# A change to a kernel

A Trainium2 kernel in raw Bass. Each change is traced through the code before it is run; then its result is given, and at the end why.

## The inputs

From the reference program:

~~~python
kernel_name = 'mk_xattn_seq_d1_seqx_r4_582dd6'
~~~

The reference program's inputs, by name, type and shape:

~~~text
x: float32 [8, 256, 1024]
ctx_4096: float32 [8, 256, 1024]
L0_xattn_Wq: float32 [1024, 1024]
L0_xattn_Aq: float32 [1024, 16]
L0_xattn_Bq: float32 [16, 1024]
L0_xattn_Wk: float32 [1024, 256]
L0_xattn_Ak: float32 [1024, 16]
L0_xattn_Bk: float32 [16, 256]
L0_xattn_Wv: float32 [1024, 256]
L0_xattn_Av: float32 [1024, 16]
L0_xattn_Bv: float32 [16, 256]
L0_xattn_Wo: float32 [1024, 1024]
L0_xattn_Ao: float32 [1024, 16]
L0_xattn_Bo: float32 [16, 1024]
~~~

## The kernel

This version passes the check below. Parts that the changes do not touch are left out, as marked.

~~~python
from contextlib import ExitStack
import concourse.bass as bass
from concourse import mybir
P = 128
NB = 8
S = 256
D = 1024
KT = D // P
HD = 32
NG = 8
GH = 4
KV = NG * HD
R = 4
LORA_SCALE = 2.0
SCORE_SCALE = float(HD) ** -0.5
SLOTS = 4 * NG
AHEAD = 4
RING = 4
M_ROWS = 8
TURN = 2
LORA_O_SLOTS = (5, 8, 9, 12, 13, 20, 21, 24, 25, 28, 29, 33)
SPLIT_SLOTS = ((3, 7, 8, 11), (3, 4, 7, 8))
LOW_SLOTS = (15, 17, 18, 19)
FIRST_SPLIT = (28, 31, 32, 33)
KM = 3 * HD + M_ROWS
FIRST = 3
GROUP_MM = 3 * KT
FILL = 9
DMA = 16
F32 = mybir.dt.float32
F32R = mybir.dt.float32r
ALU = mybir.AluOpType
ACT = mybir.ActivationFunctionType
AXIS = mybir.AxisListType.X
PROLOGUE = [("k", 0, 0), ("k", 1, 0), ("v", 0, 0), ("q", 0, 0), ("q", 1, 0), ("q", 2, 0),
            ("q", 3, 0), ("v", 1, 0)]
PRO_Q = 3
BODY = [("q", 4, 0), ("q", 5, 0), ("q", 6, 0), ("q", 7, 0), ("k", 0, 1), ("k", 1, 1),
        ("q", 0, 1), ("q", 1, 1), ("q", 2, 1), ("q", 3, 1), ("v", 0, 1), ("v", 1, 1)]
LAST = [g for g in BODY if g[2] == 0]
PRO = len(PROLOGUE)
PER = len(BODY)
SPLITS_PER = sum(g[0] != "v" for g in BODY)
SPLITS_PRO = sum(g[0] != "v" for g in PROLOGUE)
assert PER * GROUP_MM == SLOTS * FILL
FOLD_KV, FOLD_Q, FOLD_O = 0, KT, 3 * KT
FOLDS = 5 * KT
WARM_UP = 48
FOLD_SLOTS = (4, 5, 6, 8, 9, 10, 12, 13) + tuple(range(20, 28))
LAST_FILL = 6
OUT_SLOT = 16
OUT_STEPS = (2, 2, 2, 2, 5, 5, 6, 5, 5, 5, 5, 4, 5, 5, 5, 5, 4, 6, 6, 6, 6)
assert sum(OUT_STEPS) == 4 * GROUP_MM
OUT_ROWS = (23, 28, 33, 37)
EARLY, EARLY_FILL = 6, 7
W_RING = 6
def xattn(nc, xt, ct, xn, wq, wkv, wo, a4, b4kv, b4q, b4o, out):
    with ExitStack() as ctx:
        def sb(name, shape, dt):
            return ctx.enter_context(nc.sbuf_tensor(name, shape, dt))
        def sem(name):
            return ctx.enter_context(nc.semaphore(name))
        w_hl = [sb("w_hi", [P, KT, D], F32R), sb("w_lo", [P, KT, D], F32R)]
        wkv_hl = [sb("wkv_hi", [P, KT, 2 * KV], F32R), sb("wkv_lo", [P, KT, 2 * KV], F32R)]
        x_hl = [sb("x_hi", [P, KT, S], F32R), sb("x_lo", [P, KT, S], F32R)]
        c_hl = [sb("c_hi", [P, KT, S], F32R), sb("c_lo", [P, KT, S], F32R)]
        raw = sb("raw", [P, 4, 2 * S], F32)
        q_stage = sb("q_stage", [P, 2, 2, S], F32R)
        k_stage = sb("k_stage", [P, 2, 2, S], F32R)
        q_stack = sb("q_stack", [P, RING, GH, S], F32R)
        k_stack = sb("k_stack", [P, NG, S], F32R)
        v_new = sb("v_new", [P, 2, KV], F32)
        v_sb = sb("v_sb", [P, 2, KV], F32)
        stage = sb("stage", [P, 2 * D], F32)
        lora_o_sb = sb("lora_o", [P, 2, D], F32R)
        probs_t = sb("probs_t", [P, 2, 2, GH, S], F32)
        neg_max = sb("neg_max", [P, 2, 2 * GH], F32)
        max_parts = sb("max_parts", [P, 2, KM], F32)
        ones = sb("ones", [P, 2 * GH], F32)
        head_mask = sb("head_mask", [P, GH], F32)
        sums = sb("sums", [P, 2, 2 * GH], F32)
        turned_sb = sb("turned_sb", [KM, 2, S], F32)
        scales = sb("scales", [P, 2, S], F32)
        ctx_stage = sb("ctx_stage", [P, 2, S], F32)
        ident = sb("ident", [P, P], F32)
        half_ident = sb("half_ident", [P, P], F32)
        w_sum = sb("w_sum", [P, 2, 512], F32)
        pt_flat = probs_t[:].rearrange("p a b c d -> p (a b c d)")
        lora_kv_a = q_stack[:, 0:2].rearrange("p a b c -> p (a b c)")
# ... lines 90 to 101 left out
        banks = ctx.enter_context(nc.psum_tensor("banks", [P, 8, 512], F32))
        score_bank = [banks[:, i, :] for i in range(2)]
        st_bank = [banks[:, 2 + i, :] for i in range(2)]
        ctx_bank = banks[:, 4, 0:S]
        turned = banks[0:KM, 5, 0:S]
        proj_bank = [banks[:, 6 + i, :] for i in range(2)]
        q_dram = nc.dram_tensor("q_parts", [4, 2, P, S], F32, kind="Internal").ap()
        k_dram = nc.dram_tensor("k_parts", [2, 2, P, S], F32, kind="Internal").ap()
        r_dram = nc.dram_tensor("r_rows", [2, GH, S], F32, kind="Internal").ap()
        ctx_dram = nc.dram_tensor("context", [NB, NG, P, S], F32, kind="Internal").ap()
# ... lines 112 to 118 left out
        k_stacked = [sem(f"k_stacked{i}") for i in range(2)]
        ctx_stored = [sem(f"ctx_stored{i}") for i in range(2)]
        ctx_in = [sem(f"ctx_in{i}") for i in range(2)]
        rows_in = [sem(f"rows_in{i}") for i in range(2)]
# ... lines 123 to 132 left out
        fold_mm = sem("fold_mm")
        w_summed = sem("w_summed")
        w_hi_done = sem("w_hi_done")
        w_lo_dve = sem("w_lo_dve")
# ... lines 137 to 142 left out
        proj_hi = sem("proj_hi")
        proj_out = sem("proj_out")
        scores_mm = sem("scores_mm")
        max_done = sem("max_done")
# ... lines 147 to 162 left out
        o_hi_done = sem("o_hi_done")
        first_hi = sem("first_hi")
        first_lo = sem("first_lo")
        o_ready = sem("o_ready")
        o_mm = sem("o_mm")
        o_out = sem("o_out")
        block = ctx.enter_context(nc.Block())
        def split_number(i, n):
            return n * SPLITS_PER + (SPLITS_PRO + sum(g[0] != "v" for g in BODY[:i]))
        def end_slot(i, last=False):
            return FIRST + (GROUP_MM * (i + 1) - 1) // (LAST_FILL if last else FILL)
        def fold_tile(f):
            return divmod(f - FOLD_Q, 2) if f < FOLD_O else ((f - FOLD_O) % KT, (f - FOLD_O) // KT)
        def w_raw_of(f):
            return w_raw[f % W_RING] if f < FOLD_O else w_raw_o[f % 4 + 4 * (f >= FOLD_O + KT)]
        def stack_ready(engine, n):
            engine.wait_ge(lora_ready, n + 1)
            engine.wait_ge(lora_b_ready, 2 * n + 2)
        def w_landed(f):
            if f < FOLD_O:
                return w_in[f % W_RING], DMA * (f // W_RING + 1)
            return wo_in[f % 4], DMA * ((f - FOLD_O) // 4 + 1)
        def pe_adds(f):
            return f % 2 == 0 and f < FOLD_O
        def sums_to(f):
            return sum(not pe_adds(i) for i in range(f + 1))
        def adds_to(f):
            return sum(pe_adds(i) for i in range(f + 1))
        def sum_of(f):
            return w_sum[:, (sums_to(f) - 1) % 2, :]
        def lows_done(engine, f):
            engine.wait_ge(w_lo_dve, adds_to(f))
            if sums_to(f):
                engine.wait_ge(w_lo_pool, sums_to(f))
        def fold_bank(f):
            return banks[:, f % 4, :] if f < FOLD_O else proj_bank[f - FOLD_O not in (3, 4, 5)]
        def w_piece(f, part):
            if f < FOLD_Q:
                return wkv_hl[part][:, f, :]
            kt, half = fold_tile(f)
            if f >= FOLD_O:
                return wo_piece(part, kt, half)
            return w_hl[part][:, kt, 512 * half:512 * (half + 1)]
        def wo_piece(part, kt, half):
            return w_hl[part][:, kt, 512:1024] if half else wkv_hl[part][:, kt, :]
        def fold_chunks(s):
            return [FOLD_O + FOLD_SLOTS.index(s)] if s in FOLD_SLOTS else []
        def out_group(s):
            i = s - OUT_SLOT
            return range(sum(OUT_STEPS[:i]), sum(OUT_STEPS[:i + 1])) if 0 <= i < len(OUT_STEPS) else ()
        def first_out_bank(j):
            return proj_bank[j == 2]
        def lora_of(f):
            return lora_q if f < FOLD_O else lora_o
        def out_bank(i, qh, half):
            return banks[:, ((0, 6, 1, 7), (2, 3, 4, 5))[i][2 * qh + half], :]
        def need(engine, semaphore, value):
            if not isinstance(value, int) or value > 0:
                engine.wait_ge(semaphore, value)
        @block.sync
        def _(sp):
            def wait(semaphore, value):
                sp.wait_ge(semaphore, value)
                if not isinstance(value, int):
                    sp.sem_inc(sp_waits, 1)
            def load_inputs(src, b, j):
                sp.dma_start(raw[:, j, :], src[b, :, 2 * S * j:2 * S * (j + 1)]).then_inc(raw_in[j], DMA)
            def load_w(f):
                if f < FOLD_Q:
                    src = wkv[f]
                else:
                    kt, half = fold_tile(f)
                    src = (wq if f < FOLD_O else wo)[kt, :, 512 * half:512 * (half + 1)]
                before = f - (W_RING if f < FOLD_O else 4)
                if before >= (0 if f < FOLD_O else FOLD_O):
                    if pe_adds(before):
                        wait(fold_mm, before + 1)
                    else:
                        wait(w_summed, sums_to(before))
                sp.dma_start(w_raw_of(f), src).then_inc(w_landed(f)[0], DMA)
            def stack_q(g, fills_of_stage, st_before):
                wait(q_stored[g % 2], fills_of_stage * DMA)
                if not isinstance(st_before, int) or st_before > 0:
                    wait(st_mm, st_before)
                for r, part in enumerate((0, 1, 0)):
                    sp.dma_start(q_stack[HD * r:HD * (r + 1), g % RING].bitcast(F32),
                                 q_dram[g % 4, part].rearrange("(c p) n -> p c n", c=GH)).then_inc(q_stacked[g % RING], DMA)
            def load_ctx(v, i):
                parts = ctx_dram[v].rearrange("(a h) p n -> h p a n", h=2)
                for h in range(2):
                    sp.dma_start(ctx_raw[i][:, :, S * h:S * (h + 1)], parts[h]).then_inc(ctx_in[i], DMA)
            def send_q(g, count):
                wait(proj_out, count)
                sp.dma_start(q_dram[g % 4].rearrange("h p n -> p h n"),
                             q_stage[:, g % 2].bitcast(F32)).then_inc(q_stored[g % 2], DMA)
            def send_k(m, count):
                wait(proj_out, count)
                sp.dma_start(k_dram[m].rearrange("h p n -> p h n"),
                             k_stage[:, m].bitcast(F32)).then_inc(k_stored[m], DMA)
            def stack_k(m, fills, st_before):
                wait(k_stored[m], fills * DMA)
                if not isinstance(st_before, int) or st_before > 0:
                    wait(st_mm, st_before)
                for r, part in enumerate((0, 0, 1)):
                    sp.dma_start(k_stack[HD * r:HD * (r + 1), 4 * m:4 * m + 4].bitcast(F32),
                                 k_dram[m, part].rearrange("(c p) n -> p c n", c=4)).then_inc(k_stacked[m], DMA)
# ... lines 269 to 282 left out
            for j in range(4):
                wait(c_ready, j + 1)
                load_inputs(xt, 0, j)
            for f in range(FOLD_Q + 4, FOLD_Q + W_RING):
                load_w(f)
            for m in range(2):
                send_k(m, m + 1)
            for f in range(FOLD_Q + W_RING, FOLD_O):
                load_w(f)
            stack_ready(sp, 1)
# ... lines 293 to 301 left out
            for i in range(2):
                sp.sem_inc(ctx_stored[i], DMA)
                sp.sem_inc(r_spread[i], DMA)
            def body(b, first, last):
                unit0 = b * NG
                group0 = b * PER + PRO
                st0 = b * SLOTS
                fills = b * 4
                def store_ctx(g):
                    if first and g < 0:
                        return
                    wait(ctx_done, unit0 + (g + 1))
                    row = ctx_dram[b, g] if g >= 0 else ctx_dram[b - 1, g + NG]
                    sp.dma_start(row, ctx_stage[:, g % 2]).then_inc(ctx_stored[g % 2], DMA)
                def load_x(*chunks):
                    for j in chunks:
                        wait(c_ready, b * 4 + (j + 5))
                        load_inputs(xt, b + 1, j)
                def put_rows(g):
                    wait(turned_out, unit0 + (g + 2))
                    sp.dma_start(r_dram[g % 2], turned_sb[0:GH, (g + 1) % 2]).then_inc(r_stored[g % 2], DMA)
                def spread(g):
                    if first and g < 0:
                        return
                    wait(r_stored[g % 2], b * (4 * DMA) + DMA * (g // 2 + 1))
                    need(sp, ctx_done, unit0 + (g - 1))
                    sp.dma_start(scales[:, g % 2], r_dram[g % 2].unsqueeze(1).broadcast_to([GH, HD, S])
                                 ).then_inc(r_spread[g % 2], DMA)
                def send(i):
                    kind, g, _ = BODY[i] if not last else LAST[i]
                    if kind == "q":
                        send_q(g, group0 + (i + 1))
                    else:
                        send_k(g, group0 + (i + 1))
                pos = {g: i for i, g in enumerate(LAST if last else BODY)}
                if last:
                    last_body(b, fills, st0, put_rows, spread, store_ctx, lambda g: send(pos["q", g, 0]))
                    return
                spread(-1)
                store_ctx(-2)
# ... lines 342 to 383 left out
                spread(5)
                stack_q(1, fills + 5, st0 + 24)
                put_rows(6)
                send(pos["q", 3, 1])
                store_ctx(5)
                spread(6)
                stack_q(2, fills + 6, st0 + 28)
                put_rows(7)
                if b == NB - 2:
                    stack_ready(sp, 2)
                    for f in range(FOLD_O, FOLD_O + 4):
                        load_w(f)
            def load_context(b, *chunks):
                for j in chunks:
                    wait(x_ready, (b - 1) * 4 + (j + 1))
                    if b < NB:
                        load_inputs(ct, b, j)
                    else:
                        sp.dma_start(raw[:, j, :].rearrange("p (g n) -> p g n", g=2),
                                     ctx_dram[0, 2 * j:2 * j + 2].rearrange("g p n -> p g n")
                                     ).then_inc(raw_in[j], DMA)
            def last_body(b, fills, st0, put_rows, spread, store_ctx, send):
                def late_loads(*chunks):
                    for i in chunks:
                        load_w(FOLD_O + i)
                def first_loads(*chunks):
                    for j in chunks:
                        wait(c_ready, b * 4 + (j + 5))
                        load_w(FOLD_O + KT + j)
                spread(-1)
                store_ctx(-2)
                stack_q(3, fills + 2, st0)
                stack_k(1, b + 1, st0)
                late_loads(4, 5)
                put_rows(0)
                late_loads(6)
                store_ctx(-1)
                send(4)
                spread(0)
                stack_q(4, fills + 3, st0 + 4)
                late_loads(7)
                first_loads(0, 1)
                put_rows(1)
                first_loads(2)
                store_ctx(0)
                send(5)
                spread(1)
                stack_q(5, fills + 3, st0 + 8)
                first_loads(3)
                wait(w_summed, sums_to(FOLD_O + KT - 1))
                for h in range(2):
                    load_rows(0, h)
                put_rows(2)
                store_ctx(1)
                send(6)
                spread(2)
                for i in range(2):
                    wait(ctx_stored[i], DMA * (1 + 3 * NG // 2))
                stack_q(6, fills + 4, st0 + 12)
                load_ctx(1, 1)
                put_rows(3)
                store_ctx(2)
                send(7)
                spread(3)
                late_loads(12)
                stack_q(7, fills + 4, st0 + 16)
                late_loads(13)
                put_rows(4)
                late_loads(14)
                store_ctx(3)
                spread(4)
                late_loads(15)
                load_ctx(2, 0)
                put_rows(5)
                store_ctx(4)
                spread(5)
                put_rows(6)
                store_ctx(5)
                spread(6)
                store_first(0)
                put_rows(7)
                store_ctx(6)
                spread(7)
                store_first(1)
                store_ctx(7)
            def store_first(h):
                wait(o_out, 3 + h)
                sp.dma_start(out[0, P * h:P * (h + 1), :], x_rows[h]).then_inc(out_stored[h], DMA)
            def load_rows(v, h):
                sp.dma_start(x_rows[h], xn[v, P * h:P * (h + 1), :]).then_inc(rows_in[h], DMA)
            load_context(1, 0, 1, 2, 3)
            for b in range(NB):
                body(b, b == 0, b == NB - 1)
            for h in range(2):
                wait(out_stored[h], DMA * 2)
                load_rows(1, h)
            for i in range(2):
                wait(ctx_stored[i], DMA * (1 + NB * NG // 2))
            def out_batch(v):
                if v + 2 < NB:
                    wait(o_ready, v)
                    load_ctx(v + 2, v % 2)
                for h in range(2):
                    if v + 1 == NB and h == 1:
                        for half in range(2):
                            cols = slice(512 * half, 512 * (half + 1))
                            wait(o_out, v * 4 + (3 + half))
                            sp.dma_start(out[v, P:2 * P, cols], out_rows[h][:, cols]).then_inc(out_stored[h], DMA)
                        continue
                    wait(o_out, v * 4 + (2 * h + 2))
                    sp.dma_start(out[v, P * h:P * (h + 1), :], out_rows[h]).then_inc(out_stored[h], DMA)
                    if v + 1 < NB:
                        load_rows(v + 1, h)
            for v in range(1, NB):
                out_batch(v)
            for h in range(2):
                wait(out_stored[h], DMA * (NB + 1 + h))
        @block.gpsimd
        def _(pool):
# ... lines 503 to 508 left out
            def w_low(f):
                pool.wait_ge(w_hi_done, f + 1)
                nc.gpsimd.tensor_tensor(w_piece(f, 1), sum_of(f), w_piece(f, 0),
                                        ALU.subtract).then_inc(w_lo_pool, 1)
            def stack_b_lows(n, before, count):
                pool.wait_ge(lora_hi, n + 1)
                pool.wait_ge(before, count)
                _, b_raw, _, b_dst, _ = lora_stack[n]
                for i, rows in enumerate((slice(32, 64), slice(96, 128))):
                    nc.gpsimd.tensor_tensor(b_dst[rows], b_raw[rows], b_dst[rows],
                                            ALU.subtract).then_inc(lora_b_ready, 1)
                    pool.wait_ge(lora_b_ready, 2 * n + i + 1)
            stack_b_lows(0, ident_ready, 2)
            for f in range(1, FOLD_Q, 2):
                w_low(f)
            stack_b_lows(1, w_lo_pool, sums_to(FOLD_Q - 1))
            for f in range(FOLD_Q + 1, FOLD_O, 2):
                w_low(f)
            pool.wait_ge(w_lo_pool, sums_to(FOLD_O - 1))
            nc.gpsimd.memset(k_stack[3 * HD:KM].bitcast(F32), -1.0).then_inc(consts_ready, 1)
            pool.wait_ge(consts_ready, 1)
# ... lines 530 to 538 left out
            def input_high(parts, j, fills, hi_done, hi_count):
                hi = parts[0][:, 2 * j:2 * j + 2, :].rearrange("p a b -> p (a b)")
                pool.wait_ge(raw_in[j], fills * DMA)
                nc.gpsimd.tensor_tensor(hi, raw[:, j, :], ones[:, 0:1].broadcast_to([P, 2 * S]),
                                        ALU.mult).then_inc(hi_done, 1)
                pool.wait_ge(hi_done, hi_count)
            def next_high(b, j):
                input_high(x_hl, j, b * 2 + 4, x_hi_done, b * 4 + (j + 5))
            def input_split(parts, j, fills, hi_done, hi_count, ready):
                cols = [t[:, 2 * j:2 * j + 2, :].rearrange("p a b -> p (a b)") for t in parts]
                input_high(parts, j, fills, hi_done, hi_count)
                nc.gpsimd.tensor_tensor(cols[1], raw[:, j, :], cols[0], ALU.subtract).then_inc(ready, 1)
                pool.wait_ge(ready, hi_count)
# ... lines 552 to 562 left out
            def place_max(b, u, hp):
                rows, heads = slice(3 * HD, KM), slice(2 * hp, 2 * hp + 2)
                if hp == 0:
                    pool.wait_ge(turned_out, b * NG + (u + 1))
                nc.gpsimd.tensor_tensor(q_stack[rows, u % RING, heads],
                                        turned_sb[rows, u % 2].unsqueeze(1).broadcast_to([M_ROWS, 2, S]),
                                        head_mask[rows, heads].unsqueeze(2).broadcast_to([M_ROWS, 2, S]),
                                        ALU.mult).then_inc(max_placed, 1)
                pool.wait_ge(max_placed, b * (2 * NG) + (2 * u + hp + 1))
            def slot(b, s, first, last):
                u, c = divmod(s, 4)
                if s == 14 and not last:
                    pool.wait_ge(proj_mm, b * PER + (PRO + BODY.index(("q", 7, 0)) + 1))
                    next_high(b, 0)
                if last:
                    for f in fold_chunks(s - 1):
                        w_low(f)
                        pool.wait_ge(w_lo_pool, sums_to(f))
                if c == TURN and u >= 0 and not (last and u >= NG):
                    for hp in range(2):
                        place_max(b, u, hp)
                if s in SPLIT_SLOTS[last]:
                    j = SPLIT_SLOTS[last].index(s)
                    if j == 0:
                        pool.wait_ge(proj_mm, b * PER + PRO)
                    input_split(c_hl, j, b * 2 + 3, c_hi_done, b * 4 + (j + 5), c_ready)
                if s == 5:
                    pool.wait_ge(proj_out, b * PER + PRO)
                    need(pool, ctx_mm, b * NG)
                    nc.gpsimd.tensor_tensor(v_sb[:], v_new[:], ones[:, 0:2].unsqueeze(2).broadcast_to([P, 2, KV]), ALU.mult).then_inc(v_moved, 1)
                    pool.wait_ge(v_moved, b + 1)
                if 14 < s < 18 and not last:
                    next_high(b, s - 14)
            for s in range(FIRST + SLOTS):
# ... lines 597 to 600 left out
            for s in range(FIRST, SLOTS + 2):
                slot(NB - 1, s, False, True)
                if s in FIRST_SPLIT:
                    first_split(FIRST_SPLIT.index(s))
        @block.scalar
        def _(act):
            def high(parts, j, done, fills):
                act.wait_ge(raw_in[j], fills * DMA)
                nc.scalar.activation(parts[0][:, 2 * j:2 * j + 2, :].rearrange("p a b -> p (a b)"),
                                     raw[:, j, :], ACT.Copy).then_inc(done, 1)
            def w_high(f):
                if pe_adds(f):
                    act.wait_ge(fold_mm, f + 1)
                    nc.scalar.activation(w_piece(f, 0), fold_bank(f), ACT.Copy,
                                         scale=LORA_SCALE).then_inc(w_hi_done, 1)
                else:
                    act.wait_ge(w_summed, sums_to(f))
                    nc.scalar.activation(w_piece(f, 0), sum_of(f), ACT.Copy).then_inc(w_hi_done, 1)
            def proj_high(kind, i, bank, group_id, stored):
                act.wait_ge(proj_mm, group_id + 1)
                if kind == "q":
                    if stored is not None:
                        act.wait_ge(q_stored[i % 2], stored)
                    nc.scalar.activation(q_stage[:, i % 2, 0, :], proj_bank[bank][:, 0:S],
                                         ACT.Copy).then_inc(proj_hi, 1)
                else:
                    if stored is not None:
                        act.wait_ge(k_stored[i], stored)
                    nc.scalar.activation(k_stage[:, i, 0, :], proj_bank[bank][:, 0:S],
                                         ACT.Copy, scale=-SCORE_SCALE).then_inc(proj_hi, 1)
            def exps(b, s):
# ... lines 632 to 641 left out
            def exp_turned(b, u, j):
                t, hp = divmod(j, 2)
                act.wait_ge(st_mm, b * SLOTS + (4 * u + j + 1))
                if j == 0:
                    need(act, ctx_mm, b * NG + (u - 1))
                nc.scalar.activation(
                    probs_t[:, u % 2, t, 2 * hp:2 * hp + 2, :].rearrange("p a b -> p (a b)"),
                    st_bank[j % 2], ACT.Exp, scale=-1.0).then_inc(st_exp, 1)
            def build_stack(n):
                a_raw, _, a_dst, _, loads = lora_stack[n]
                half = a_raw.shape[1] // 2
                act.wait_ge(lora_in[n], DMA * loads)
                nc.scalar.activation(a_dst[:, half:], a_raw[:, half:], ACT.Copy).then_inc(lora_hi_act, 1)
            build_stack(0)
            for j in range(2):
                high(c_hl, j, c_hi_done, 1)
            for f in range(FOLD_O):
                if f == FOLD_Q:
                    build_stack(1)
# ... lines 661 to 669 left out
            def proj_highs(b, s, last):
                for i, (kind, gi, nxt) in enumerate(LAST if last else BODY):
                    if end_slot(i, last) + 1 == s and kind != "v":
                        fills = b * 4 + (4 * nxt + gi // 2) if kind == "q" else b + 1
                        proj_high(kind, gi, i % 2, b * PER + (PRO + i), fills * DMA)
            def slot(b, s, first, last):
                u, c = divmod(s, 4)
                if last:
                    proj_highs(b, s, last)
                if not (first and u < 1) and not (last and u > NG):
                    exp_turned(b, u - 1, c)
                if not last and (s > FIRST or s == FIRST and not first):
                    proj_highs(b, s, last)
                if s + AHEAD > 0 and not (last and s + AHEAD - 1 >= SLOTS):
                    exps(b, s + AHEAD - 1)
                if first and s == 0:
# ... lines 686 to 688 left out
                if last:
                    for f in fold_chunks(s):
                        w_high(f)
            for s in range(-AHEAD, FIRST + SLOTS):
# ... lines 693 to 698 left out
            def o_high(v):
                act.wait_ge(ctx_in[v % 2], (v + 1) // 2 * 2 * DMA)
                act.wait_ge(o_mm, 4 * (v - 1))
                nc.scalar.activation(o_parts[v % 2][0][:].rearrange("p (a b) n -> p a (b n)", b=2), ctx_raw[v % 2],
                                     ACT.Copy).then_inc(o_hi_done, 1)
# ... lines 704 to 706 left out
        def _(dve):
            def build_stack(n):
                a_raw, b_raw, a_dst, b_dst, loads = lora_stack[n]
                half = a_raw.shape[1] // 2
                dve.wait_ge(lora_in[n], DMA * loads)
                nc.vector.tensor_copy(b_dst, b_raw).then_inc(lora_hi, 1)
                nc.vector.tensor_copy(a_dst[:, 0:half], a_raw[:, 0:half]).then_inc(lora_hi_a, 1)
                dve.wait_ge(lora_hi_a, n + 1)
                dve.wait_ge(lora_hi_act, n + 1)
                nc.vector.tensor_tensor(a_dst[64:128], a_raw[64:128], a_dst[64:128],
                                        ALU.subtract).then_inc(lora_ready, 1)
            def build_stack_o(step):
                a_raw, b_raw, a_dst, b_dst, loads = lora_stack[2]
                if step == 0:
                    dve.wait_ge(lora_in[2], DMA * loads)
                if step < 6:
                    raw_part, part, i = ((b_raw, b_dst, step) if step < 4 else (a_raw, a_dst, step - 4))
                    cols = slice(256 * i, 256 * (i + 1))
                    nc.vector.tensor_copy(part[:, cols], raw_part[:, cols]).then_inc(lora_o_part, 1)
                else:
                    kind, i = divmod(step - 6, 2)
                    rows = (slice(32, 64), slice(96, 128), slice(64, 128))[kind]
                    raw_part, part = (b_raw, b_dst) if kind < 2 else (a_raw, a_dst)
                    cols = slice(512 * i, 512 * (i + 1))
                    dve.wait_ge(lora_o_part, 6)
                    dve.wait_ge(lora_hi_act, 3)
                    nc.vector.tensor_tensor(part[rows, cols], raw_part[rows, cols], part[rows, cols], ALU.subtract
                                            ).then_inc((lora_ready if kind == 2 else lora_b_ready) if i else lora_o_part, 1)
            def w_total(f):
                dve.wait_ge(fold_mm, f + 1)
                dve.wait_ge(*w_landed(f))
                if sums_to(f) > 2:
                    dve.wait_ge(w_lo_pool, sums_to(f) - 2)
                nc.vector.scalar_tensor_tensor(
                    out=sum_of(f), in0=fold_bank(f), scalar=LORA_SCALE, in1=w_raw_of(f),
                    op0=ALU.mult, op1=ALU.add).then_inc(w_summed, 1)
            def w_low(f):
                dve.wait_ge(w_hi_done, f + 1)
                nc.vector.scalar_tensor_tensor(
                    out=w_piece(f, 1), in0=fold_bank(f), scalar=LORA_SCALE, in1=w_piece(f, 0),
                    op0=ALU.mult, op1=ALU.subtract).then_inc(w_lo_dve, 1)
            def proj_low(kind, i, bank, group_id, splits, moves):
                src = proj_bank[bank][:, 0:S]
                if kind == "v":
                    dve.wait_ge(proj_mm, group_id + 1)
                    need(dve, v_moved, moves)
                    nc.vector.tensor_copy(v_new[:, i, :], src).then_inc(proj_out, 1)
                elif kind == "k":
                    dve.wait_ge(proj_hi, splits)
                    nc.vector.scalar_tensor_tensor(
                        out=k_stage[:, i, 1, :], in0=src, scalar=-SCORE_SCALE, in1=k_stage[:, i, 0, :],
                        op0=ALU.mult, op1=ALU.subtract).then_inc(proj_out, 1)
                else:
                    dve.wait_ge(proj_hi, splits)
                    nc.vector.tensor_tensor(q_stage[:, i % 2, 1, :], src, q_stage[:, i % 2, 0, :],
                                            ALU.subtract).then_inc(proj_out, 1)
            def row_max(b, s):
                u, c = divmod(s, 4)
                dve.wait_ge(scores_mm, b * SLOTS + (s + 1))
                nc.vector.tensor_reduce(out=neg_max[:, u % 2, 2 * c:2 * c + 2],
                                        in_=score_bank[c % 2].rearrange("p (h t) -> p h t", h=2),
                                        axis=AXIS, op=ALU.min).then_inc(max_done, 1)
            def split_max(b, u):
                both = neg_max[:, u % 2, :].rearrange("p (a h) -> p a h", a=2)
                hi, lo = (max_parts[:, :, 3 * HD + GH * i:3 * HD + GH * (i + 1)] for i in range(2))
                dve.wait_ge(max_done, b * SLOTS + (4 * u + 4))
                need(dve, max_turned, b * NG + u)
                nc.vector.tensor_copy(hi.bitcast(F32R), both).then_inc(max_hi, 1)
                dve.wait_ge(max_hi, b * NG + (u + 1))
                nc.vector.tensor_tensor(lo, both, hi, ALU.subtract).then_inc(max_split, 1)
            def reciprocal(b, u):
                dve.wait_ge(exp_done, b * SLOTS + (4 * u + 4))
                dve.wait_ge(max_turned, b * NG + (u + 1))
                nc.vector.reciprocal(max_parts[:, :, 0:GH],
                                     sums[:, u % 2, :].rearrange("p (a h) -> p a h", a=2)).then_inc(rsum_done, 1)
            def copy_turned(b, u):
                dve.wait_ge(max_turned, b * NG + (u + 1))
                need(dve, max_placed, b * (2 * NG) + 2 * (u - 1))
                need(dve, r_stored[(u + 1) % 2], b * (4 * DMA) + DMA * ((u - 3) // 2 + 1))
                nc.vector.tensor_copy(turned_sb[:, u % 2, :], turned).then_inc(turned_out, 1)
            def normalize(b, u):
                dve.wait_ge(r_spread[u % 2], b * (4 * DMA) + DMA * (u // 2 + 2))
                dve.wait_ge(ctx_mm, b * NG + (u + 1))
                dve.wait_ge(ctx_stored[u % 2], b * (4 * DMA) + DMA * (u // 2 + 1))
                nc.vector.tensor_tensor(ctx_stage[:, u % 2, :], ctx_bank, scales[:, u % 2, :],
                                        ALU.mult).then_inc(ctx_done, 1)
            def input_low(parts, j, hi_done, ready, count):
                cols = [t[:, 2 * j:2 * j + 2, :].rearrange("p a b -> p (a b)") for t in parts]
                dve.wait_ge(hi_done, count)
                nc.vector.tensor_tensor(cols[1], raw[:, j, :], cols[0], ALU.subtract).then_inc(ready, 1)
            build_stack(0)
            for f in range(0, FOLD_O, 2):
                if f == FOLD_Q:
                    build_stack(1)
# ... lines 801 to 804 left out
                if f == 0:
                    for j in range(2):
                        input_low(c_hl, j, c_hi_done, c_ready, j + 1)
                w_total(f + 1)
                w_low(f)
                if f < 4:
                    input_low(c_hl, 2 + f // 2, c_hi_done, c_ready, 3 + f // 2)
                if f == FOLD_Q:
                    proj_low("v", 0, 0, PRO_Q - 1, None, 0)
            for g in range(EARLY - PRO_Q):
                proj_low("q", g, (g + PRO_Q) % 2, g + PRO_Q, 3 + g, None)
            dve.wait_ge(consts_ready, 4)
            def proj_lows(b, s, last):
                for i, (kind, gi, nxt) in enumerate(LAST if last else BODY):
                    if end_slot(i, last) + 1 == s:
                        proj_low(kind, gi, i % 2, b * PER + (PRO + i),
                                 split_number(i + 1, b) if kind != "v" and not last else
                                 b * SPLITS_PER + (SPLITS_PRO + i + 1),
                                 b + 1)
            def first_rows(j):
                half, qh = divmod(j, 2)
                cols = slice(512 * half, 512 * (half + 1))
                dve.wait_ge(rows_in[qh], DMA)
                dve.wait_ge(o_mm, j + 1)
                nc.vector.tensor_tensor(x_rows[qh][:, cols], first_out_bank(j), x_rows[qh][:, cols],
                                        ALU.add).then_inc(o_out, 1)
            def slot(b, s, first, last):
                u, c = divmod(s, 4)
                if last:
                    if s in OUT_ROWS:
                        first_rows(OUT_ROWS.index(s))
                if s + AHEAD > 0 and not (last and s + AHEAD - 1 >= SLOTS):
                    row_max(b, s + AHEAD - 1)
                here = u >= 0 and not (last and u >= NG)
                if c == 0 and here:
                    split_max(b, u)
                if c == TURN and u >= 0 and not (last and u > NG):
                    copy_turned(b, u)
                if c == 3 and here:
                    reciprocal(b, u)
                if c == 3 and not (first and u < 2):
                    normalize(b, u - 2)
                if first and s == 0:
                    proj_low("q", 3, EARLY % 2, EARLY, 6, None)
                if s < FIRST:
                    return
                if s == FIRST:
                    proj_low("v", 1, 1, b * PER + (PRO - 1), None, b)
                if first and s in LORA_O_SLOTS:
                    build_stack_o(LORA_O_SLOTS.index(s))
                if last:
                    for f in fold_chunks(s):
                        w_total(f)
                proj_lows(b, s, last)
                if not last:
                    if s in LOW_SLOTS:
                        j = LOW_SLOTS.index(s)
                        input_low(x_hl, j, x_hi_done, x_ready, b * 4 + (j + 5))
            for s in range(-AHEAD, FIRST + SLOTS):
                slot(0, s, True, False)
            with dve.Fori(1, NB - 1) as b:
                for s in range(FIRST, FIRST + SLOTS):
                    slot(b, s, False, False)
            for s in range(FIRST, SLOTS + 8):
                slot(NB - 1, s, False, True)
            for h in range(2):
                dve.sem_inc(out_stored[h], DMA)
            def o_low(v):
                i = v % 2
                dve.wait_ge(o_hi_done, v - 1)
                hi, lo = (t[:].rearrange("p (a b) n -> p a (b n)", b=2) for t in o_parts[i])
                nc.vector.tensor_tensor(lo, ctx_raw[i], hi, ALU.subtract).then_inc(o_ready, 1)
            def rows_out(v, i):
                for h in range(2):
                    dve.wait_ge(rows_in[h], v * DMA + DMA)
                    dve.wait_ge(out_stored[h], v * DMA + DMA)
                    for half in range(2):
                        dve.wait_ge(o_mm, v * 4 + (2 * h + half + 1))
                        cols = slice(512 * half, 512 * (half + 1))
                        nc.vector.tensor_tensor(out_rows[h][:, cols], out_bank(i, h, half),
                                                x_rows[h][:, cols], ALU.add).then_inc(o_out, 1)
            dve.wait_ge(o_ready, 1)
            for v in range(1, NB):
                if v + 1 < NB:
                    o_low(v + 1)
                rows_out(v, v % 2)
        @block.tensor
        def _(pe):
            def fold_mms(f):
                before = f - (4 if f < FOLD_O else 1)
                if before >= (0 if f < FOLD_O else FOLD_O):
                    if pe_adds(before):
                        pe.wait_ge(w_lo_dve, adds_to(before))
                    else:
                        pe.wait_ge(w_summed, sums_to(before))
                bank = fold_bank(f)
                if pe_adds(f):
                    pe.wait_ge(*w_landed(f))
                if f < FOLD_Q:
                    pieces = [(slice(KV * i, KV * (i + 1)), lora_kv_a[:, D * i + P * f:D * i + P * (f + 1)],
                               lora_kv_b[:, KV * i:KV * (i + 1)]) for i in range(2)]
                else:
                    kt, half = fold_tile(f)
                    lora_a, lora_b = lora_of(f)
                    pieces = [(slice(0, 512), lora_a[:, P * kt:P * (kt + 1)],
                               lora_b[:, 512 * half:512 * (half + 1)])]
                for cols, a, b in pieces:
                    if pe_adds(f):
                        nc.tensor.matmul(bank[:, cols], half_ident[:], w_raw_of(f)[:, cols],
                                         start=True, stop=False)
                    last = nc.tensor.matmul(bank[:, cols], a, b, start=not pe_adds(f), stop=True)
                last.then_inc(fold_mm, 1)
            def group_step(kind, i, bank, k):
                kt, product = divmod(k, 3)
                w_part, t_part = ((0, 0), (0, 1), (1, 0))[product]
                if kind == "q":
                    lhs, rhs = w_hl[w_part][:, kt, P * i:P * (i + 1)], x_hl[t_part][:, kt, :]
                elif kind == "k":
                    lhs, rhs = wkv_hl[w_part][:, kt, P * i:P * (i + 1)], c_hl[t_part][:, kt, :]
                else:
                    lhs, rhs = c_hl[t_part][:, kt, P * i:P * (i + 1)], wkv_hl[w_part][:, kt, KV:2 * KV]
                mm = nc.tensor.matmul(proj_bank[bank][:, 0:S], lhs, rhs, start=(k == 0),
                                      stop=(k == GROUP_MM - 1))
                if k == GROUP_MM - 1:
                    mm.then_inc(proj_mm, 1)
            def inputs_ready(kind, i, k, batches):
                if i == 0 and kind in "qk" and k % 6 == 0:
                    pe.wait_ge(x_ready if kind == "q" else c_ready, batches * 4 + (k // 6 + 1))
# ... lines 933 to 944 left out
            def stacks_ready(b, g):
                pe.wait_ge(q_stacked[g % RING], b * (6 * DMA) + 3 * DMA * (g // RING + 1))
                if g % 4 == 0:
                    pe.wait_ge(k_stacked[g // 4], b * (3 * DMA) + 3 * DMA)
            def turn_max(b, u, drained):
                if not drained:
                    pe.wait_ge(max_split, b * NG + (u + 1))
                need(pe, rsum_done, b * NG + u)
                need(pe, turned_out, b * NG + u)
                for qh in range(2):
                    last = nc.tensor.transpose(turned[:, P * qh:P * (qh + 1)], max_parts[:, qh, :], ident[:])
                last.then_inc(max_turned, 1)
            def scores_t(b, u, j):
                t, hp = divmod(j, 2)
                if j < 2:
                    pe.wait_ge(max_placed, b * (2 * NG) + (2 * u + j + 1))
                need(pe, st_exp, b * SLOTS + (4 * u + j - 1))
                nc.tensor.matmul(
                    st_bank[j % 2], k_stack[0:KM, u % NG, P * t:P * (t + 1)],
                    q_stack[0:KM, u % RING, 2 * hp:2 * hp + 2, :].rearrange("p a b -> p (a b)"),
                    start=True, stop=True).then_inc(st_mm, 1)
# ... lines 966 to 978 left out
            def out_step(i, bank, qh, half, k):
                kt, product = divmod(k, 3)
                w_part, t_part = ((0, 0), (0, 1), (1, 0))[product]
                mm = nc.tensor.matmul(
                    bank, o_parts[i][t_part][:, kt, P * qh:P * (qh + 1)],
                    wo_piece(w_part, kt, half),
                    start=(k == 0), stop=(k == GROUP_MM - 1))
                if k == GROUP_MM - 1:
                    mm.then_inc(o_mm, 1)
            pe.wait_ge(ident_ready, 1)
            with pe.Fori(0, WARM_UP // 8) as _:
                for _ in range(8):
                    nc.tensor.transpose(proj_bank[0][:, 0:P], ident[:], ident[:])
            pe.wait_ge(ident_ready, 2)
            stack_ready(pe, 0)
            for f in range(FOLD_Q):
                fold_mms(f)
            for j, (kind, i, _) in enumerate(PROLOGUE):
                if j == PRO_Q:
                    stack_ready(pe, 1)
                    for f in range(FOLD_Q, FOLD_O):
                        fold_mms(f)
                if j == EARLY:
                    break
                if j >= 2:
                    pe.wait_ge(proj_out, j - 1)
                for k in range(GROUP_MM):
                    inputs_ready(kind, i, k, 0)
                    if j == 0 and k % 3 == 0:
                        lows_done(pe, k // 3)
                    if j == PRO_Q and k % 3 == 0:
                        lows_done(pe, FOLD_Q + 2 * (k // 3) + 1)
                    group_step(kind, i, j % 2, k)
            pe.wait_ge(consts_ready, 4)
            def slot(b, s, first, last):
                u, c = divmod(s, 4)
                if last:
                    for f in fold_chunks(s):
                        if f == FOLD_O:
                            stack_ready(pe, 2)
                        if f - FOLD_O in (0, 3, 6, 8):
                            pe.wait_ge(proj_out, b * PER + (PRO + (0, 3, 6, 8).index(f - FOLD_O) + (f == FOLD_O + KT)))
                        fold_mms(f)
                if c == TURN and u >= 0 and not (last and u > NG):
                    turn_max(b, u, last and u >= NG)
                if not (first and u < 1) and not (last and u > NG):
                    scores_t(b, u - 1, c)
                if s < FIRST:
                    lo = EARLY_FILL * (s + AHEAD)
                    groups, todo = PROLOGUE[EARLY:], range(lo, lo + EARLY_FILL)
                else:
                    fill = LAST_FILL if last else FILL
                    lo = fill * (s - FIRST)
                    groups, todo = LAST if last else BODY, range(lo, lo + fill)
                for k in todo:
                    j, step = divmod(k, GROUP_MM)
                    if j >= len(groups):
                        break
                    kind, i, nx = groups[j]
                    if step == 0:
                        pe.wait_ge(proj_out, EARLY + j - 1 if s < FIRST else
                                   b * PER + (PRO + j - 1))
                        if last and j >= 1:
                            pe.wait_ge(w_summed, sums_to(FOLD_O + (2, 5, 7)[j - 1]))
                    if nx:
                        inputs_ready(kind, i, step, b + 1)
                    group_step(kind, i, j % 2, step)
                if last:
                    for step in out_group(s):
                        j, k = divmod(step, GROUP_MM)
                        half, qh = divmod(j, 2)
                        if step == 0:
                            pe.wait_ge(c_ready, 4 * NB + 4)
                            pe.wait_ge(proj_out, b * PER + (PRO + 3))
                        if k == 0 and j == 1:
                            pe.wait_ge(o_out, 1)
                        if k == 0 and j == 2:
                            pe.wait_ge(w_summed, sums_to(FOLDS - 1))
                        if k == 0 and j == 3:
                            pe.wait_ge(o_out, 2)
                        if qh == 0 and k % 3 == 0:
                            lows_done(pe, FOLD_O + KT * half + k // 3)
                        out_step(0, first_out_bank(j), qh, half, k)
                if c == 0 and not (first and u < 2):
                    context(b, u - 2)
                if not (last and s + AHEAD >= SLOTS):
                    scores(b, s + AHEAD)
            for s in range(-AHEAD, FIRST + SLOTS):
                slot(0, s, True, False)
            with pe.Fori(1, NB - 1) as b:
                for s in range(FIRST, FIRST + SLOTS):
                    slot(b, s, False, False)
            for s in range(FIRST, SLOTS + 5):
                slot(NB - 1, s, False, True)
            def out_batch(v, i, first):
                pe.wait_ge(o_ready, v)
                for qh in range(2):
                    if first and qh:
                        pe.wait_ge(ctx_done, NB * NG)
                    for half in range(2):
                        if not first:
                            pe.wait_ge(o_out, v * 4 + (2 * qh + half - 7))
                        for k in range(GROUP_MM):
                            out_step(i, out_bank(i, qh, half), qh, half, k)
            out_batch(1, 1, True)
            pe.wait_ge(o_out, 4)
            with pe.Fori(1, NB // 2) as pair:
                for i in range(2):
                    out_batch(pair * 2 + i, i, False)
def kernel(**inputs):
# ... lines 1089 to 1091 left out
    def w(name):
        return np.asarray(inputs["L0_xattn_" + name])
    def by_columns(a):
        a = np.asarray(a).transpose(0, 2, 1).reshape(NB, KT, P, S)
        return a.transpose(0, 2, 1, 3).reshape(NB, P, KT * S)
    def stacked(a):
        t = np.zeros((R, P // R, a.shape[1]), a.dtype)
        t[:, :a.shape[0]] = a
        return t.reshape(P, a.shape[1])
    x = np.asarray(inputs["x"])
    arrays = {
        "xt": by_columns(x),
        "ct": by_columns(inputs["ctx_4096"]),
        "xn": x,
        "wq": w("Wq").reshape(KT, P, D),
        "wkv": np.concatenate([w("Wk"), w("Wv")], axis=1).reshape(KT, P, 2 * KV),
        "wo": w("Wo").reshape(KT, P, D),
        "a4": np.stack([stacked(w(n).T) for n in ("Ak", "Av", "Aq", "Ao")]),
        "b4kv": stacked(np.concatenate([w("Bk"), w("Bv")], axis=1)),
# ... lines 1111 to 1116 left out
    args = [nc.dram_tensor(n, a.shape, mybir.dt.from_np(a.dtype), kind="ExternalInput").ap()
            for n, a in arrays.items()]
    out = nc.dram_tensor("out", (NB, S, D), F32, kind="ExternalOutput").ap()
    xattn(nc, *args, out)
    r = run_bass_kernel_spmd(nc, [arrays], core_ids=[0])
    return r.results[0]["out"]
~~~

## The check

Each version is built for the chip and then run in the instruction-level simulator with its race detector on. The run must end, and the outputs must be finite and agree with the reference within bounds. A version can fail by a data race, a semaphore race, a deadlock, NaN or inf, wrong values, a read of memory that it has not written, or a refusal by the build. The simulator fills memory that was never written with NaN and refuses most reads of bytes that still belong to an earlier tile.

## Change 1, to the kernel above

~~~diff
--- before.py
+++ after.py
@@ -46,12 +46,12 @@
 FOLD_KV, FOLD_Q, FOLD_O = 0, KT, 3 * KT
 FOLDS = 5 * KT
 WARM_UP = 48
-FOLD_SLOTS = (4, 5, 6, 8, 9, 10, 12, 13) + tuple(range(20, 28))
+FOLD_SLOTS = (4, 5, 8, 9, 12, 13, 16, 17) + tuple(range(20, 28))
 LAST_FILL = 6
-OUT_SLOT = 16
-OUT_STEPS = (2, 2, 2, 2, 5, 5, 6, 5, 5, 5, 5, 4, 5, 5, 5, 5, 4, 6, 6, 6, 6)
+OUT_SLOT = 18
+OUT_STEPS = (2, 2, 5, 5, 5, 5, 5, 5, 5, 5, 4, 6, 6, 6, 6, 6, 6, 6, 6)
 assert sum(OUT_STEPS) == 4 * GROUP_MM
-OUT_ROWS = (23, 28, 33, 37)
+OUT_ROWS = (24, 29, 33, 37)
 EARLY, EARLY_FILL = 6, 7
 W_RING = 6
 def xattn(nc, xt, ct, xn, wq, wkv, wo, a4, b4kv, b4q, b4o, out):
@@ -195,7 +195,7 @@
             if sums_to(f):
                 engine.wait_ge(w_lo_pool, sums_to(f))
         def fold_bank(f):
-            return banks[:, f % 4, :] if f < FOLD_O else proj_bank[f - FOLD_O not in (3, 4, 5)]
+            return banks[:, f % 4, :] if f < FOLD_O else proj_bank[f - FOLD_O not in (2, 3, 6, 7)]
         def w_piece(f, part):
             if f < FOLD_Q:
                 return wkv_hl[part][:, f, :]
@@ -840,6 +840,9 @@
                     split_max(b, u)
                 if c == TURN and u >= 0 and not (last and u > NG):
                     copy_turned(b, u)
+                if last:
+                    for f in fold_chunks(s):
+                        w_total(f)
                 if c == 3 and here:
                     reciprocal(b, u)
                 if c == 3 and not (first and u < 2):
@@ -852,9 +855,6 @@
                     proj_low("v", 1, 1, b * PER + (PRO - 1), None, b)
                 if first and s in LORA_O_SLOTS:
                     build_stack_o(LORA_O_SLOTS.index(s))
-                if last:
-                    for f in fold_chunks(s):
-                        w_total(f)
                 proj_lows(b, s, last)
                 if not last:
                     if s in LOW_SLOTS:
@@ -1016,8 +1016,8 @@
                     for f in fold_chunks(s):
                         if f == FOLD_O:
                             stack_ready(pe, 2)
-                        if f - FOLD_O in (0, 3, 6, 8):
-                            pe.wait_ge(proj_out, b * PER + (PRO + (0, 3, 6, 8).index(f - FOLD_O) + (f == FOLD_O + KT)))
+                        if f - FOLD_O in (0, 2, 4, 6, 8):
+                            pe.wait_ge(proj_out, b * PER + (PRO + (f - FOLD_O) // 2))
                         fold_mms(f)
                 if c == TURN and u >= 0 and not (last and u > NG):
                     turn_max(b, u, last and u >= NG)
@@ -1039,7 +1039,7 @@
                         pe.wait_ge(proj_out, EARLY + j - 1 if s < FIRST else
                                    b * PER + (PRO + j - 1))
                         if last and j >= 1:
-                            pe.wait_ge(w_summed, sums_to(FOLD_O + (2, 5, 7)[j - 1]))
+                            pe.wait_ge(w_summed, sums_to(FOLD_O + 2 * j - 1))
                     if nx:
                         inputs_ready(kind, i, step, b + 1)
                     group_step(kind, i, j % 2, step)
@@ -1049,7 +1049,7 @@
                         half, qh = divmod(j, 2)
                         if step == 0:
                             pe.wait_ge(c_ready, 4 * NB + 4)
-                            pe.wait_ge(proj_out, b * PER + (PRO + 3))
+                            pe.wait_ge(w_summed, sums_to(FOLD_O + KT - 1))
                         if k == 0 and j == 1:
                             pe.wait_ge(o_out, 1)
                         if k == 0 and j == 2:
~~~

### Trace

1. The hunks in order.
 - Constants: `FOLD_SLOTS` puts output-weight folds 0..7 at slots 4,5,8,9,12,13,16,17, with folds 8..15 still at 20..27. `OUT_SLOT` is 18, with new `OUT_STEPS` and `OUT_ROWS`.
 - `fold_bank`: for f-FOLD_O in (2,3,6,7) the tile is `proj_bank[0]`, otherwise `proj_bank[1]`.
 - DVE `slot`: `w_total` moves ahead of `reciprocal` and `normalize`.
 - PE folds: `proj_out` waits before folds 0,2,4,6,8.
 - PE groups: wait on `w_summed` to fold 2j-1.
 - PE out group, step 0: the `proj_out` wait for PRO+3 becomes `w_summed` to fold 7.

2. Constants. `OUT_STEPS` is 2,2, eight 5s, 4, eight 6s: 4+40+4+48 = 96 = 4*24, so the assert holds. It has 19 entries, slots 18..36, and PE runs `range(FIRST, SLOTS + 5)`, up to 36. Running totals: 24 at the end of slot 23, 48 at slot 28, 72 at slot 32, 96 at slot 36. Each group therefore starts on a slot boundary (24, 29, 33). `OUT_ROWS` 24, 29, 33, 37 each come one slot after a group ends, and DVE runs to slot 39.

3. Q groups of the last batch. With `LAST_FILL` 6 each takes four slots: q4 in 3..6 (bank 0), q5 in 7..10 (bank 1), q6 in 11..14 (bank 0), q7 in 15..18 (bank 1). `end_slot` + 1 gives drains at 7, 11, 15, 19. Folds 0,1 at 4,5 use bank 1 beside q4. Folds 2,3 at 8,9 use bank 0 beside q5. Folds 4,5 at 12,13 use bank 1 beside q6. Folds 6,7 at 16,17 use bank 0 beside q7. No fold shares a bank with an open accumulation group. That matters because `start` clears the written bits of the whole bank over the touched quadrants, as the Trainium skill's PSUM page states.

4. Can a fold overwrite an undrained projection? Fold 0 waits `proj_out` at b*PER+PRO, which covers the last v group in bank 1. Fold 2 waits PRO+1 (q4 out of bank 0), fold 4 PRO+2 (q5 out of bank 1), fold 6 PRO+3 (q6 out of bank 0), fold 8 PRO+4 (q7 out of bank 1). `proj_low` for q waits `proj_hi`, so the ScalarE read is finished as well. `(f - FOLD_O) // 2` gives 0,1,2,3,4 exactly.

5. Can a group overwrite an unread fold? q5 waits `sums_to(FOLD_O + 1)`, q6 fold 3, q7 fold 5. Those are the last folds in their banks. For f ≥ FOLD_O `pe_adds` is false, so ScalarE and Pool read `sum_of(f)` in SBUF, and `w_total` is the only PSUM reader. Successive folds wait on `w_summed` of the one before. Closed by `pe.wait_ge(w_summed, sums_to(FOLD_O + 2 * j - 1))`.

6. Out group 0 writes `first_out_bank(0)` = bank 0 from slot 18, after fold 7 at 17. The new wait is `sums_to(FOLD_O + KT - 1)`, fold 7 itself. Is the removed `proj_out` PRO+3 wait still needed? PE passed it before fold 6, in program order, so q6 is already drained. Group 1 (bank 0) waits `o_out` 1. Group 2 (bank 1) waits for fold 15. Group 3 (bank 0) waits `o_out` 2, issued by DVE in slot 29. Folds 8..15 stay in bank 1 while groups 0 and 1 stay in bank 0.

7. Weights read by the out groups. At qh == 0, `lows_done(pe, FOLD_O + KT * half + k // 3)` precedes each kt. Fold 7's low part is Pool slot 18 and its first reader is k=23, in PE slot 23. Fold 15's low is Pool slot 28, and group 2 starts at 29. The low subtraction waits `w_hi_done`, so the high part is covered. Folds 8+ overwrite columns 512:1024 that q7 reads, but fold 8 waits for q7's `proj_out`.

8. DVE order. Could `w_total` ahead of `reciprocal` or `normalize` block? No fold slot is 7, 11, 15 or 19, so its order against `proj_lows` never matters. At slots 23 and 27 it does precede both. At 23 it needs fold 11 from PE (first in PE's slot, waiting only on fold 10's sum), `w_in` for fold 11, and Pool's low of fold 9. PE and Pool reach these without reciprocal(5) or normalize(3). At 27, fold 15's load follows `store_ctx(3)`, which needs normalize(3) from slot 23, already done. At slots 22 and 26 `copy_turned` still precedes it; PE's turn follows its fold, and that fold needs only the prior slot's sum.

9. `w_sum` ring of two: `w_total` waits `w_lo_pool` at `sums_to(f) - 2`. Fold 3 at slot 9 needs Pool's low of fold 1, done in Pool slot 6. Fold 2 needs fold 0, Pool slot 5. ScalarE's read precedes the Pool one through `w_hi_done`. The ring is guarded whatever the spacing.

10. Sync queue, where later sums could create a cycle. `late_loads(6)` waits for fold 2, now DVE slot 8. Behind it stand `store_ctx(-1)`, `send(4)`, `spread(0)` and `stack_q(4)`. Their consumers are normalize(0) at slot 11, normalize(1) at 15, the q6 stage at 15, and scores of unit 4 issued in PE slot 12. None precedes DVE slot 8.
 `late_loads(7)` waits for fold 3 at slot 9. `put_rows(1)`, `store_ctx(0)`, `send(5)`, `spread(1)` and `stack_q(5)` follow, needed at the earliest by normalize(1) at 15 and PE slot 16.

11. The largest shift: `wait(w_summed, sums_to(FOLD_O + KT - 1))` moves from DVE slot 13 to 17. Behind it are `load_rows`, `put_rows(2)`, `store_ctx(1)`, `send(6)`, `spread(2)`, `stack_q(6)`. Is any needed by slot 17?
 - `spread(2)` feeds normalize(2) at 19.
 - `put_rows(2)` is required by copy_turned(5) at 22; copy_turned(4) at 18 needs only `put_rows(1)`.
 - `store_ctx(1)` is for normalize(3) at 23.
 - `stack_q(6)` is for scores in PE slot 20.
 - `send(6)` only feeds stack 6; q7 needs `q_stored[1]` from `send(5)`.
 - The rows are for DVE slot 24.
 Fold 7's own raw data was loaded ahead of this wait, and PE slot 16's scores use stack 5, issued ahead too. No cycle closes.

12. Later loads: `late_loads(12)` waits for fold 8 (slot 20), after `send(7)` (slot 19), for a fold at 24. `late_loads(13)` to `(15)` wait for folds 9..11 and reach slots 25..27. `store_first(0)` waits `o_out` 3 at DVE slot 33, ahead of `put_rows(7)`, whose own source is slot 34. `store_first(1)` waits slot 37, ahead of `store_ctx(7)` at 39. Neither blocks its producer.

13. Left out: the aliases at lines 90 to 101, `first_split`, and parts of `scores`, `exps` and `context`. `load_rows` stays behind fold 7, whose raw tile is the last in slots 0..3 of `w_raw_o`. `load_ctx(1, 1)` is only later than before, while q-group slots do not move. The printed lines show no new exposure there.

14. Weighing. The riskiest new access is the first out matmul on bank 0, right after folds 6 and 7, closed by `pe.wait_ge(w_summed, sums_to(FOLD_O + KT - 1))`. The riskiest wait is the sync queue's on fold 7, whose dependents all fall at DVE slot 18 or later. No fault is found, so the version is expected to pass, the residual risk being the unseen parts.

Verdict before the run: it passes the check (chance of passing: 91 in 100).

### Result

The version deadlocked.

~~~text
DeadlockException: Deadlock detected!
simulate(): machine quiescent with 6 timeline(s) still parked — deadlock:
  Core 0: DVE waits for SP, SP waits for DVE.
  The program has branches, so an instruction said to be still to come may never run.
  Core 0: DVE is stuck at I-3537 (EventSemaphore, just before kernel.py:791): r_spread1 (Sem172) is 464 and must be >= 480. SP I-1200 (DMACopy, kernel.py:328) would add 16, but comes 4 instructions after I-1193, where SP is stuck; 3 more instructions would add to it.
  Core 0: SP is stuck at I-1193 (DMACopy, kernel.py:242): w_summed (Sem145) is 18 and must be >= 19. DVE I-3551 (TensorScalarPtr, kernel.py:740) would add 1, but comes 8 instructions after I-3537, where DVE is stuck; 9 more instructions would add to it.
  Core 0: ACT is stuck at I-2539 (EventSemaphore, just before kernel.py:647): st_mm (Sem165) is 236 and must be >= 237. PE I-5803 (Matmult, kernel.py:962) would add 1, but comes 3 instructions after I-5799, where PE is stuck; 19 more instructions would add to it.
  Core 0: PL is stuck at I-1722 (TensorTensor, kernel.py:511): w_hi_done (Sem146) is 30 and must be >= 31. ACT I-2545 (Activation, kernel.py:618) would add 1, but comes 4 instructions after I-2539, where ACT is stuck; 9 more instructions would add to it.
  Core 0: PE is stuck at I-5799 (EventSemaphore, just before kernel.py:915): proj_out (Sem155) is 94 and must be >= 95. DVE I-3540 (TensorTensor, kernel.py:761) would add 1, but comes 2 instructions after I-3537, where DVE is stuck; 1 more instruction would add to it.
~~~

## Trying a fix

SP needs `w_summed` 19: folds 1, 3 to 23 give 12 sums, so 19 is output fold 6. Stack 5 and the row loads come later, so the waiting load is `first_loads(2)`, fold 10, whose `before` is fold 6. The new `FOLD_SLOTS` moved fold 6 from slot 12 to 16. Behind that load stands `spread(1)`, whose 16 would lift `r_spread1` from 464 to 480 (7*64 + 32), which `normalize` of unit 1 needs in DVE slot 15. So slot 15 waits for slot 16. PE's `proj_out` 95, q6, also drains later in slot 15; ACT and Pool follow. `stack_q(5)`, needed by PE slot 16, lies behind it too. The load must follow both; fold 10 needs it only at slot 22, so moving it keeps its guard.

~~~diff
--- before.py
+++ after.py
@@ -425,10 +425,9 @@
                 first_loads(0, 1)
                 put_rows(1)
-                first_loads(2)
                 store_ctx(0)
                 send(5)
                 spread(1)
                 stack_q(5, fills + 3, st0 + 8)
-                first_loads(3)
+                first_loads(2, 3)
                 wait(w_summed, sums_to(FOLD_O + KT - 1))
                 for h in range(2):
~~~

`spread(1)` and `stack_q(5)` now wait on nothing later than DVE slot 13, through `first_loads(0, 1)`, so slots 15 and 16 can run. Loads 10 and 11 then follow folds 6 and 7, with their waits and semaphore counts unchanged. `spread(2)`, behind fold 7 at slot 17, still precedes slot 19, and later loads keep their margins. The remaining risk is a hidden alias or a second fault that the deadlock masked in the left-out lines. Chance of passing: 90 in 100.

The patched version passed the check.

The run confirms that moving `first_loads(2)` removes the cycle; the patched version was not run on a chip. "The load must follow both" is false: PE issues fold 6 first in slot 16, so only `spread(1)` must precede the load. The patch cures the fault, with slightly more order than needed, and keeps the new fold slots. Directly behind `spread(1)` is another place, untested. PE's need of stack 5 rests on left-out `scores`.

## Why change 1 failed

The deciding rule is in the code and the message: each engine stands at a wait until it is met, and here each of two increments lies behind the other's wait. In the starting kernel fold 6 ran three slots before that `normalize`; this slot order was the protection. A chip would hang as well (not run): the Trainium skill's page on debugging hangs names unsatisfiable semaphore waits as a cause.

The trace in hindsight. Step 10 went wrong. Its list of what follows `late_loads(7)` left out `first_loads(0, 1)` and `first_loads(2)`, which are printed among the listed commands. `first_loads` calls the same `load_w` as the late loads, so it carries fold waits too.

Taking `before` for j = 0, 1, 2, 3 gives folds 4, 5, 6, 7, now at slots 12, 13, 16, 17. The step itself placed normalize(1) at 15, so 16 against 15 would have shown the cycle.

Step 11 called the explicit wait on fold 7 the largest shift (13 to 17). Fold 6 shifts just as far, and its wait stands ahead of `spread(1)`. That step's conclusion holds only for the commands behind the fold 7 wait. Step 8 also named `w_in` for fold 11, where `w_landed` returns `wo_in`. The forecast in step 14 rested on this incomplete queue walk.

To carry over. When work moves that an in-order queue waits for, expand every helper on that queue into its waits. Then compare the point that satisfies each wait with the first point that needs any command queued behind it; where both fall in one slot, the order within the slot decides.
